# A change to a kernel

A Trainium2 kernel in raw Bass. Each change is traced through the code before it is run; then its result is given, and at the end why.

## The kernel

This version passes the check below. Lines that stand in the diff are not repeated here, as marked.

~~~python
from contextlib import ExitStack
import numpy as np
import concourse.bass as bass
from concourse import mybir
F32 = mybir.dt.float32
F32R = mybir.dt.float32r
I16 = mybir.dt.int16
I32 = mybir.dt.int32
ALU = mybir.AluOpType
ACT = mybir.ActivationFunctionType
P = 128
BATCH = 512
D = 128
TABLES = 26
SLOTS = TABLES + 1
# ... lines 16 to 36 stand in the diff
ROW_PITCH = 40
# ... lines 38 to 77 stand in the diff
        pairs_s = sb("pairs_s", [P, K_TILES, K_PAIRS])
        pairs = sb("pairs", [P, K_TILES, P])
        w_sb = sb("w_sb", [P, W_END])
        w1_sum = sb("w1_sum", [P, HID1])
        col_sb = sb("col_sb", [P, columns.shape[1]])
        h1 = sb("h1", [P, HID1 // P, P])
        h2 = sb("h2", [P, HID2 // P, P])
        table_load = sb("table_load", [1, 2])
        y_row = sb("y_row", [1, BATCH])
        prod = ctx.enter_context(nc.psum_tensor("prod", [P, MATMULS, SLOT_PITCH], F32))
        half_bank = [prod[:, h * MATMULS // 2:(h + 1) * MATMULS // 2, :].rearrange("p j g -> p (j g)")
                     for h in range(2)]
        bank = [ctx.enter_context(nc.psum_tensor(f"bank{i}", [P, 512], F32)) for i in range(6)]
        l1_bank = [bank[0], bank[1]]
        pt_bank = [bank[2], half_bank[0], half_bank[1]]
        y_bank = bank[2]
# ... lines 94 to 119 stand in the diff
        s_ready_act = sem("s_ready_act")
        s_ready_dve = sem("s_ready_dve")
        s_tr = sem("s_tr")
        s_pack = [sem(f"s_pack{g}") for g in range(NG)]
        s_prod = sem("s_prod")
        s_blk = sem("s_blk")
        s_wrap = sem("s_wrap")
        s_pick = [sem(f"s_pick{k}") for k in range(K_TILES)]
        s_ptr = sem("s_ptr")
        s_pair = [sem(f"s_pair{k}") for k in range(K_TILES)]
        s_l1 = sem("s_l1")
        s_h1_act = sem("s_h1_act")
        s_h1_dve = sem("s_h1_dve")
        s_l2 = sem("s_l2")
        s_h2_act = sem("s_h2_act")
        s_h2_dve = sem("s_h2_dve")
        s_l3 = sem("s_l3")
        s_y = sem("s_y")
        s_out = sem("s_out")
        blocks = inter_s[:, 0:SLOTS * ROW_PITCH].rearrange("s (g f) -> s g f", f=ROW_PITCH)
        def part_of(part, slots, r):
            n = n_rows[r] * D
            return part[:, r // 2 % slots, r % 2 * n:(r % 2 + 1) * n]
        def raw(r):
# ... lines 144 to 159 stand in the diff
            return rows.rearrange("s (g f) -> s g f", g=K_ROWS)[:, :, 0:HALF]
        def picked(k):
            return pairs_s[:, k, :].rearrange("s (g f) -> s g f", g=K_ROWS)
        def slots(first, n):
# ... lines 164 to 173 stand in the diff
            return (slots(first, n), known[:, first:first + n, t * P:(t + 1) * P].rearrange(
                "d f (q j) -> d q j f", q=QUADS))
# ... lines 176 to 204 stand in the diff
        @block.gpsimd
        def _(pool):
            nc.gpsimd.memset(ident[:], 0.0).then_inc(s_zero, 1)
            pool.wait_ge(s_zero, 1)
# ... lines 209 to 264 stand in the diff
                    if g >= T_BANKS:
                        pe.wait_ge(s_pack[g - T_BANKS], p + 1)
# ... lines 267 to 279 stand in the diff
                                        weights[:, n * P:(n + 1) * P], x,
                                        start=(weights is w1_sum and n % 2 == 0), stop=last,
                                        skip_group_check=True)
            def dense_part(samples):
                for n in range(HID1 // P):
# ... lines 285 to 292 stand in the diff
            for r in range(SPREAD):
                nc.tensor.matmul(id_bank[r][:], row_of[:, r, :], id_exact[:], start=True, stop=True
# ... lines 295 to 312 stand in the diff
                for i in range(MATMULS):
                    for q in range(QUADS):
                        x = xT[:, i, q, 0:SLOTS]
                        mm = nc.tensor.matmul(prod[SLOT_PITCH * q:SLOT_PITCH * q + SLOTS, i, 0:SLOTS], x, x,
                                              start=True, stop=True)
                mm.then_inc(s_prod, 1)
                turn_next(p, (0, 1))
                for k in range(K_TILES):
                    pe.wait_ge(s_pick[k], p)
                    if k == 0:
                        pe.wait_ge(s_y, p)
                    nc.tensor.transpose(pt_bank[k][0:K_PAIRS, 0:P], pairs_s[:, k, :],
                                        ident[:]).then_inc(s_ptr, 1)
                pe.wait_ge(s_pair[0], p)
                for n in range(HID1 // P):
                    layer1(n, w1_pairs(0), pairs[0:K_PAIRS, 0, :], False)
                for n in range(HID1 // P):
                    for k in range(1, K_TILES):
                        if n == 0:
                            pe.wait_ge(s_pair[k], p)
# ... lines 333 to 339 stand in the diff
                        for c in (2 * half, 2 * half + 1):
                            first = W2 + c * HID2 + m * P
                            mm = nc.tensor.matmul(l2_bank[m][:, 0:P], w_sb[:, first:first + P], h1[:, c, :],
# ... lines 343 to 359 stand in the diff
                                          h2[:, m, :], start=(m == 0), stop=(m == HID2 // P - 1))
                mm.then_inc(s_l3, 1)
        @block.vector
# ... lines 363 to 428 stand in the diff
                if t >= 1:
                    dve.wait_ge(s_pick[1], t)
                for rows in (slice(0, K_ROWS), slice(K_ROWS, SLOTS)):
                    nc.vector.transpose(blocks[:, rows, 0:MATMULS],
                                        prod[:, :, rows].rearrange("p j g -> p g j")).then_inc(s_blk, 1)
                dve.wait_ge(s_blk, 2 * t + 2)
                nc.vector.tensor_copy(blocks[:, SLOTS - HALF:SLOTS, SLOTS:SLOTS + HALF],
                                      blocks[:, SLOTS - HALF:SLOTS, 0:HALF]).then_inc(s_wrap, 1)
                dve.wait_ge(s_wrap, t + 1)
                nc.vector.tensor_copy(picked(2), partners(2)).then_inc(s_pick[2], 1)
                if more:
# ... lines 440 to 448 stand in the diff
                    h = nc.vector.tensor_scalar(h1[:, n, :], l1_bank[1][:, (n - 2) * P:(n - 1) * P],
                                                col_sb[:, B1 + n:B1 + n + 1], 0.0, ALU.add, ALU.max)
                h.then_inc(s_h1_dve, 1)
                if more:
                    pack_group(t + 1, 2)
# ... lines 454 to 518 stand in the diff
                    if k == 0:
                        act.wait_ge(s_blk, 2 * t + 1)
                    else:
                        act.wait_ge(s_wrap, t + 1)
                    nc.scalar.copy(picked(k), partners(k)).then_inc(s_pick[k], 1)
                for k in (0, 1):
                    act.wait_ge(s_ptr, t * K_TILES + k + 1)
# ... lines 526 to 552 stand in the diff
    import concourse.bacc as bacc
    from concourse.bass_utils import run_bass_kernel_spmd
    tables = [np.asarray(inputs[f"tbl_{f}"]) for f in range(TABLES)]
    by_size = sorted(range(TABLES), key=lambda f: tables[f].shape[0])
    small = by_size[:RESIDENT]
    large = sorted(by_size[RESIDENT:])
    feature = [0] + [f + 1 for f in small + large]
    def padded(a, rows):
        return np.pad(a, ((0, rows - a.shape[0]), (0, 0)))
    per_part = {f: -(-tables[f].shape[0] // P) for f in small}
    resident = {f: padded(tables[f], P * per_part[f]) for f in small}
    row_of = {}
    for a in range(SLOTS):
        for b in range(a + 1, SLOTS):
            row_of[a, b] = D + len(row_of)
    order = []
    for g in range(SLOTS):
        for k in range(1, HALF + 1):
            a, b = feature[g], feature[(g + k) % SLOTS]
            order.append(row_of[min(a, b), max(a, b)])
    w1 = np.asarray(inputs["W_top1"])
    w2 = np.asarray(inputs["W_top2"])
    pair_rows = w1[order].reshape(K_TILES, K_PAIRS, HID1)
    ids = np.asarray(inputs["ids"])
    per_tile = ids.reshape(TILES, P, TABLES)
    columns = [np.asarray(inputs[name]).reshape(-1, P).T for name in ("b_top1", "b_top2", "W_top3")]
# ... lines 579 to 591 stand in the diff
        "columns": np.concatenate(columns + row_id, axis=1),
    }
    nc = bacc.Bacc("TRN2", target_bir_lowering=False, num_devices=1)
    sent, aps = {}, {}
    for name, a in arrays.items():
        a = np.ascontiguousarray(a)
# ... lines 598 to 606 stand in the diff
~~~

## The check

Each version is built for the chip and then run in the instruction-level simulator with its race detector on. The run must end, and the outputs must be finite and agree with the reference within bounds. A version can fail by a data race, a semaphore race, a deadlock, NaN or inf, wrong values, a read of memory that it has not written, or a refusal by the build. The simulator fills memory that was never written with NaN and refuses most reads of bytes that still belong to an earlier tile.

## Change 1, to the kernel above

~~~diff
--- before.py
+++ after.py
@@ -16,21 +16,19 @@
 SLOT_PITCH = 32
 HID1, HID2 = 512, 256
 TILES = BATCH // P
-EARLY, LATE = 8, 4
-RESIDENT = EARLY + LATE
+RESIDENT = 11
 GATHERED = TABLES - RESIDENT
-COLUMNS = LATE + GATHERED
-FIRST_SLOT = 1 + EARLY
-FIRST_GROUPS = [(0, 4), (4, 4), (8, 4), (12, 4), (16, 2)]
-LATER_GROUPS = [(4, 4), (8, 4), (12, 3), (15, 2), (17, 1)]
-NG = 5
+FIRST_SLOT = 1 + RESIDENT
+GROUPS = [(0, 4), (4, 4), (8, 4), (12, 3)]
+NG = len(GROUPS)
 T_BANKS = 3
-PAIRS = [(r, r + 1) for r in range(0, RESIDENT, 2)]
-EARLY_PAIRS = EARLY // 2
+PAIRS = [tuple(range(r, min(r + 2, RESIDENT))) for r in range(0, RESIDENT, 2)]
 RAW_PAIRS = 3
 SPLIT_PAIRS = 2
 MASKS = 6
+PIECE = 4
 AHEAD = 3
+ON_ACT = [0, 2, 1, 0, 0, 0]
 QUADS = 4
 MATMULS = P // QUADS
 HALF = (SLOTS - 1) // 2
@@ -38,40 +36,38 @@
 K_ROWS = 9
 K_PAIRS = K_ROWS * HALF
 K_TILES = SLOTS // K_ROWS
-EARLY_GROUPS = [[0], [1], [2, 3], []]
 SPREAD = 6
-MASKS_AHEAD = 3
-WARM_UP, WARM_KEEP = 2, 4
+WARM_UP, WARM_KEEP = 4, 2
 KNOWN_ON_DVE = 6
 B1, B2, W3, ROW_ID = 0, HID1 // P, HID1 // P + HID2 // P, HID1 // P + 2 * (HID2 // P)
 W1D, W1P, W2, W_END = 0, 2 * HID1, (2 + K_TILES) * HID1, (2 + K_TILES) * HID1 + (HID1 // P) * HID2
-def build(nc, dense_t, ids, spread_ids, other_ids, early, late, gathered, weights, columns, out):
-    n_rows = [a.shape[1] // (2 * D) for a in early for _ in range(2)] + [t.shape[0] // P for t in late]
-    assert all(n_rows[a] == n_rows[b] for a, b in PAIRS)
+def build(nc, dense_t, ids, spread_ids, other_ids, resident, gathered, weights, columns, out):
+    n_rows = [a.shape[1] // (len(p) * D) for a, p in zip(resident, PAIRS) for _ in p]
     kinds = sorted(set(n_rows))
     row_id = {n: ROW_ID + sum(kinds[:i]) for i, n in enumerate(kinds)}
     most = max(n_rows)
-    first_step = [sum(n_rows[a] for a, _ in PAIRS[:b]) for b in range(len(PAIRS) + 1)]
-    single = n_rows[0]
-    assert AHEAD <= single and 2 * MASKS > single
-    def masks_to(step):
-        return step + min(step, single)
+    first_step = [sum(n_rows[p[0]] for p in PAIRS[:b]) for b in range(len(PAIRS) + 1)]
+    pieces = n_rows[0] // PIECE
+    assert n_rows[0] == n_rows[1] == pieces * PIECE
+    def made_on_dve(b, k):
+        return first_step[b] + k + 1 - sum(ON_ACT[:b + 1])
     with ExitStack() as ctx:
         def sb(name, shape, dt=F32):
             return ctx.enter_context(nc.sbuf_tensor(name, shape, dt))
         def sem(name):
             return ctx.enter_context(nc.semaphore(name))
         ids_sb = sb("ids_sb", [P, ids.shape[1]], I32)
-        emb = sb("emb", [P, COLUMNS + GATHERED, D])
+        emb = sb("emb", [P, 2 * GATHERED, D])
         ident = sb("ident", [P, P])
         table = sb("table", [P, RAW_PAIRS, 2 * most * D])
         high = sb("high", [P, SPLIT_PAIRS, 2 * most * D], F32R)
         low = sb("low", [P, SPLIT_PAIRS, 2 * most * D], F32R)
         ids_h = sb("ids_h", [P, RESIDENT, BATCH], I16)
         id_rows = sb("id_rows", [SPREAD, BATCH], I16)
-        id_exact = sb("id_exact", [SPREAD, BATCH], F32R)
-        row_of = sb("row_of", [SPREAD, SPREAD, P], F32R)
+        id_exact = sb("id_exact", [P, BATCH], F32R)
+        row_of = sb("row_of", [P, SPREAD, P], F32R)
         mask = sb("mask", [P, MASKS, 2, BATCH], F32R)
+        apart = sb("apart", [P, 2, BATCH], I16)
         known = sb("known", [D, 1 + RESIDENT, BATCH])
         xT = sb("xT", [D, MATMULS, QUADS, SLOT_PITCH])
         inter_s = sb("inter_s", [P, SLOTS * (ROW_PITCH + 1) + 1])
@@ -94,26 +90,33 @@
         t_bank = [bank[3], bank[4], bank[5]]
         l2_bank = half_bank
         id_bank = l1_bank + t_bank + [y_bank]
-        look_banks = [l1_bank, half_bank, l1_bank, half_bank, [t_bank[0], t_bank[2]], half_bank]
+        look_banks = [l1_bank, half_bank] * 3
         s_ids = sem("s_ids")
+        s_warm = sem("s_warm")
         s_spread_ids = sem("s_spread_ids")
         s_other_ids = sem("s_other_ids")
+        s_id_zero = sem("s_id_zero")
         s_id_exact = sem("s_id_exact")
         s_row_of = sem("s_row_of")
         s_spread = sem("s_spread")
         s_ids_h = sem("s_ids_h")
-        s_table = [sem(f"s_table{i}") for i in range(1 + len(PAIRS))]
+        s_ids_h_dve = sem("s_ids_h_dve")
+        s_piece = [sem(f"s_piece{i}") for i in range(2 * pieces)]
+        s_table = {b: sem(f"s_table{b}") for b in range(1, len(PAIRS))}
         s_dense = sem("s_dense")
         s_w = sem("s_w")
         s_col = sem("s_col")
-        s_gather_first = [sem(f"s_gather_first{g}") for g in range(NG)]
         s_gather = [[sem(f"s_gather{i}_{g}") for g in range(NG)] for i in range(2)]
         s_first = sem("s_first")
         s_zero = sem("s_zero")
         s_ident = sem("s_ident")
         s_w1sum = sem("s_w1sum")
         s_mask = sem("s_mask")
+        s_apart = sem("s_apart")
+        s_mask_act = sem("s_mask_act")
         s_used = sem("s_used")
+        s_high_piece = sem("s_high_piece")
+        s_low_piece = sem("s_low_piece")
         s_high = sem("s_high")
         s_low = sem("s_low")
         s_known = sem("s_known")
@@ -144,16 +147,19 @@
             return part_of(table, RAW_PAIRS, r)
         def split(part, r):
             return part_of(part, SPLIT_PAIRS, r)
-        def samples(b):
-            return slice(0 if b < EARLY_PAIRS else P, BATCH)
+        def piece(part, i):
+            n = PIECE * D
+            return part(i % 2)[:, i // 2 * n:(i // 2 + 1) * n]
+        def raw_piece(i):
+            n = PIECE * D
+            first = (i % 2 * n_rows[0] + i // 2 * PIECE) * D
+            return resident[0][:, first:first + n]
         def looked(r):
-            n = BATCH - samples(r // 2).start
-            return look_banks[r // 2][r % 2][:, 0:n]
-        def made(step, b):
-            return mask[:, step % MASKS, :, samples(b)]
-        def made_single(r, k):
-            i = r * single + k
-            return mask[:, i // 2 % MASKS, i % 2, :]
+            return look_banks[r // 2][r % 2][:, 0:BATCH]
+        def made(step):
+            return mask[:, step % MASKS, :, :]
+        def spread_by_act(r):
+            return r + (r == 0)
         def partners(k):
             first = (ROW_PITCH + 1) * K_ROWS * k + 1
             rows = inter_s[:, first:first + K_ROWS * (ROW_PITCH + 1)]
@@ -164,10 +170,8 @@
             return xT[:, :, :, first:first + n].rearrange("d j q f -> d q j f")
         def group_bank(g):
             return t_bank[g % T_BANKS]
-        def groups(t):
-            return LATER_GROUPS if t else FIRST_GROUPS
         def pack(t, g):
-            first, n = groups(t)[g]
+            first, n = GROUPS[g]
             return (slots(FIRST_SLOT + first, n),
                     group_bank(g)[:, 0:n * P].rearrange("d (f q j) -> d q j f", f=n, q=QUADS))
         def pack_known(t, first, n):
@@ -176,29 +180,27 @@
         def pack_looked(r):
             return (slots(1 + r, 1), looked(r)[:, 0:P].rearrange("d (f q j) -> d q j f", f=1, q=QUADS))
         def keep_looked(r):
-            return known[:, 1 + r, samples(r // 2)], looked(r)
+            return known[:, 1 + r, :], looked(r)
         def rows(t, c):
-            return emb[:, c if t % 2 == 0 else COLUMNS - LATE + c, :]
+            return emb[:, t % 2 * GATHERED + c, :]
         def w1_pairs(k):
             return w_sb[0:K_PAIRS, W1P + k * HID1:W1P + (k + 1) * HID1]
         block = ctx.enter_context(nc.Block())
         @block.sync
         def _(sp):
             sp.dma_start(ids_sb[:], ids).then_inc(s_ids, 16)
-            n = single * D
-            for r in range(2):
-                sp.dma_start(raw(r), early[0][:, r * n:(r + 1) * n]).then_inc(s_table[r], 16)
-            for b in range(1, EARLY_PAIRS):
+            for i in range(2 * pieces):
+                sp.dma_start(piece(raw, i), raw_piece(i)).then_inc(s_piece[i], 16)
+            for b in range(1, len(PAIRS)):
                 if b == RAW_PAIRS:
                     sp.dma_start(ids_h[:, SPREAD:, :], other_ids.partition_broadcast(P)).then_inc(s_other_ids, 16)
                     sp.dma_start(known[:, 0, :], dense_t).then_inc(s_dense, 16)
-                    sp.wait_ge(s_low, 2)
-                sp.dma_start(table[:, b % RAW_PAIRS, 0:2 * n_rows[2 * b] * D], early[b]).then_inc(s_table[1 + b], 16)
-            sp.dma_start(w_sb[:], weights).then_inc(s_w, 16)
-            for r in range(EARLY, RESIDENT):
-                sp.wait_ge(s_low, 2 * (r // 2 - RAW_PAIRS) + 2)
-                sp.dma_start(raw(r), late[r - EARLY].rearrange("(p k) d -> p (k d)", p=P)
-                             ).then_inc(s_table[1 + r // 2], 16)
+                    sp.wait_ge(s_low_piece, 2 * pieces)
+                elif b > RAW_PAIRS:
+                    sp.wait_ge(s_low, 2 * (b - RAW_PAIRS))
+                sp.dma_start(table[:, b % RAW_PAIRS, 0:resident[b].shape[1]], resident[b]).then_inc(s_table[b], 16)
+                if b == RAW_PAIRS:
+                    sp.dma_start(w_sb[:], weights).then_inc(s_w, 16)
             sp.wait_ge(s_y, 1 + TILES)
             sp.dma_start(out.rearrange("b o -> o b"), y_row[:]).then_inc(s_out, 16)
             sp.wait_ge(s_out, 16)
@@ -209,56 +211,95 @@
             nc.gpsimd.affine_select(out=ident[:], in_=ident[:], compare_op=ALU.not_equal, fill=1.0, base=0,
                                     pattern=[[-1, P]], channel_multiplier=1).then_inc(s_ident, 1)
             pool.wait_ge(s_ids, 16)
+            def hold(t, i):
+                if (t, i) == (1, 0):
+                    pool.wait_ge(s_used, first_step[2])
+                if (t, i) == (1, 8):
+                    pool.wait_ge(s_used, first_step[3] + 2)
+                if (t, i) == (2, 0):
+                    pool.wait_ge(s_used, first_step[4] + 3)
+                if (t, i) == (2, 6):
+                    pool.wait_ge(s_used, first_step[5] + 3)
+                if (t, i) == (2, 10):
+                    pool.wait_ge(s_prod, 1)
+                if (t, i) == (3, 0):
+                    pool.wait_ge(s_l1, 2)
+                if (t, i) == (3, 4):
+                    pool.wait_ge(s_prod, 2)
+                if (t, i) == (3, 9):
+                    pool.wait_ge(s_l1, 4)
+                if (t, i) == (3, 13):
+                    pool.wait_ge(s_prod, 3)
             for t in range(TILES):
-                column = COLUMNS + (t - 1) * GATHERED - LATE if t else 0
-                for g, (first, n) in enumerate(groups(t)):
+                for g, (first, n) in enumerate(GROUPS):
                     if t >= 2:
-                        turned = [h for h, (c, m) in enumerate(groups(t - 2)) if c < first + n]
-                        pool.wait_ge(s_tr, NG * (t - 2) + turned[-1] + 1)
+                        pool.wait_ge(s_tr, NG * (t - 2) + g + 1)
                     for c in range(first, first + n):
+                        hold(t, c)
+                        i = t * GATHERED + c
                         nc.gpsimd.indirect_dma_start(
                             out=rows(t, c), out_offset=None, in_=gathered[c],
-                            in_offset=bass.IndirectOffsetOnAxis(ap=ids_sb[:, column + c:column + c + 1], axis=0),
-                        ).then_inc(s_gather[t % 2][g] if t else s_gather_first[g], 16)
+                            in_offset=bass.IndirectOffsetOnAxis(ap=ids_sb[:, i:i + 1], axis=0),
+                        ).then_inc(s_gather[t % 2][g], 16)
         @block.tensor
         def _(pe):
+            def upper(r, k):
+                nc.tensor.matmul(looked(r), split(high, r)[:, k * D:(k + 1) * D], made(k)[:, r, :],
+                                 start=(k == 0), stop=False)
+            def lower(r, k):
+                return nc.tensor.matmul(looked(r), split(low, r)[:, k * D:(k + 1) * D], made(k)[:, r, :],
+                                        start=False, stop=(k == n_rows[r] - 1))
             def look_up_first():
-                for r in range(2):
-                    pe.wait_ge(s_high, r + 1)
-                    for k in range(single):
-                        pe.wait_ge(s_mask, r * single + k + 1)
-                        nc.tensor.matmul(looked(r), split(high, r)[:, k * D:(k + 1) * D], made_single(r, k),
-                                         start=(k == 0), stop=False)
-                        if k == AHEAD - 1:
-                            pe.wait_ge(s_low, r + 1)
-                        for i in range(0 if k == AHEAD - 1 else k, k + 1) if k >= AHEAD - 1 else ():
-                            nc.tensor.matmul(looked(r), split(low, r)[:, i * D:(i + 1) * D], made_single(r, i),
-                                             start=False, stop=(i == single - 1)).then_inc(s_used, 1)
+                for i in range(pieces):
+                    first = i * PIECE
+                    ahead = range(first, first + (AHEAD if i == 0 else 1))
+                    for r in PAIRS[0]:
+                        pe.wait_ge(s_high_piece, 2 * i + r + 1)
+                        for k in ahead:
+                            if r == 0:
+                                pe.wait_ge(s_mask, k + 1)
+                            upper(r, k)
+                    for r in PAIRS[0]:
+                        pe.wait_ge(s_low_piece, 2 * i + r + 1)
+                        for k in ahead:
+                            mm = lower(r, k)
+                            if r == 1:
+                                mm.then_inc(s_used, 1)
+                    for k in range(first + len(ahead), first + PIECE):
+                        pe.wait_ge(s_mask, k + 1)
+                        for r in PAIRS[0]:
+                            upper(r, k)
+                        for r in PAIRS[0]:
+                            mm = lower(r, k)
+                        mm.then_inc(s_used, 1)
             def look_up(b):
                 n = n_rows[2 * b]
                 for k in range(n):
                     step = first_step[b] + k
-                    pe.wait_ge(s_mask, masks_to(step + 1))
-                    if k == 0:
-                        pe.wait_ge(s_high, 2 * b + 2)
-                    for r in PAIRS[b]:
-                        for part in (high, low):
-                            if k == 0 and part is low:
-                                pe.wait_ge(s_low, r + 1)
+                    if k < ON_ACT[b]:
+                        pe.wait_ge(s_mask_act, sum(ON_ACT[:b]) + k + 1)
+                    else:
+                        pe.wait_ge(s_mask, made_on_dve(b, k))
+                    for part, s_part in ((high, s_high), (low, s_low)):
+                        for r in PAIRS[b]:
+                            if k == 0:
+                                pe.wait_ge(s_part, r - 1)
                             mm = nc.tensor.matmul(looked(r), split(part, r)[:, k * D:(k + 1) * D],
-                                                  made(step, b)[:, r % 2, :],
+                                                  made(step)[:, r % 2, :],
                                                   start=(k == 0 and part is high),
                                                   stop=(k == n - 1 and part is low))
                     mm.then_inc(s_used, 1)
             def turn(t, g):
-                first, n = groups(t)[g]
+                first, n = GROUPS[g]
                 for i in range(n):
                     mm = nc.tensor.transpose(group_bank(g)[:, i * P:(i + 1) * P], rows(t, first + i), ident[:])
                 mm.then_inc(s_tr, 1)
             def turn_first(g):
                 if g >= T_BANKS:
                     pe.wait_ge(s_pack[g - T_BANKS], 1)
-                pe.wait_ge(s_gather_first[g], 16 * FIRST_GROUPS[g][1])
+                else:
+                    pe.wait_ge(s_ids_h, spread_by_act(id_bank.index(t_bank[g])))
+                pe.wait_ge(s_gather[0][g], 16 * GROUPS[g][1])
                 turn(0, g)
             def turn_next(p, some):
                 def bank_free(g):
@@ -267,13 +308,13 @@
                 with nc.tensor.If(p == 2):
                     for g in some:
                         bank_free(g)
-                        pe.wait_ge(s_gather[0][g], 16 * LATER_GROUPS[g][1])
+                        pe.wait_ge(s_gather[0][g], 32 * GROUPS[g][1])
                         turn(2, g)
                 with nc.tensor.Else():
                     with nc.tensor.If(p < TILES):
                         for g in some:
                             bank_free(g)
-                            pe.wait_ge(s_gather[1][g], (p + 1) * (8 * LATER_GROUPS[g][1]))
+                            pe.wait_ge(s_gather[1][g], (p + 1) * (8 * GROUPS[g][1]))
                             turn(1, g)
             def layer1(n, weights, x, last):
                 return nc.tensor.matmul(l1_bank[n // 2][:, (n % 2) * P:(n % 2 + 1) * P],
@@ -285,8 +326,8 @@
                     layer1(n, w1_sum, known[:, 0, samples], False)
             def keep_busy(n):
                 for _ in range(n):
-                    nc.tensor.matmul(half_bank[1][:, 0:P], ident[:], ident[:], start=True, stop=True)
-            pe.wait_ge(s_ident, 1)
+                    nc.tensor.matmul(half_bank[1][:, 0:P], pairs[:, 0, :], pairs[:, 0, :], start=True, stop=True)
+            pe.wait_ge(s_warm, 1)
             keep_busy(WARM_UP)
             pe.wait_ge(s_row_of, 1)
             pe.wait_ge(s_id_exact, 1)
@@ -295,18 +336,17 @@
                                  ).then_inc(s_spread, 1)
             keep_busy(WARM_KEEP)
             look_up_first()
-            pe.wait_ge(s_ids_h, SPREAD)
-            for b in range(EARLY_PAIRS):
+            pe.wait_ge(s_ident, 1)
+            for b in range(1, len(PAIRS)):
+                if b <= NG:
+                    turn_first(b - 1)
                 if b >= 2:
                     pe.wait_ge(s_known, 2 * b - 2)
-                if b >= 1:
-                    look_up(b)
-                for g in EARLY_GROUPS[b]:
-                    turn_first(g)
-            pe.wait_ge(s_known, 6)
+                look_up(b)
+            pe.wait_ge(s_known, 2 * len(PAIRS) - 2)
+            pe.wait_ge(s_ids_h, spread_by_act(SPREAD - 1))
             pe.wait_ge(s_w1sum, 1)
             dense_part(slice(0, P))
-            turn_first(NG - 1)
             with nc.tensor.Fori(1, TILES + 1) as p:
                 pe.wait_ge(s_ready_act, p)
                 pe.wait_ge(s_ready_dve, p)
@@ -333,7 +373,7 @@
                         mm = layer1(n, w1_pairs(k), pairs[0:K_PAIRS, k, :], k == K_TILES - 1)
                     if n % 2:
                         mm.then_inc(s_l1, 1)
-                turn_next(p, (2, 3))
+                turn_next(p, (2,))
                 for half in range(2):
                     pe.wait_ge((s_h1_act, s_h1_dve)[half], p)
                     for m in range(HID2 // P):
@@ -343,17 +383,9 @@
                                                   start=(c == 0), stop=(c == HID1 // P - 1))
                         if half == 1:
                             mm.then_inc(s_l2, 1)
+                turn_next(p, (3,))
                 with nc.tensor.If(p < TILES):
                     dense_part(bass.ds((p % TILES) * P, P))
-                turn_next(p, (4,))
-                with nc.tensor.If(p == 1):
-                    pe.wait_ge(s_pack[2], 2)
-                    pe.wait_ge(s_pack[3], 2)
-                    pe.wait_ge(s_h2_act, 1)
-                    pe.wait_ge(s_h2_dve, 1)
-                    for b in range(EARLY_PAIRS, len(PAIRS)):
-                        look_up(b)
-                    pe.wait_ge(s_known, 8)
                 for m in range(HID2 // P):
                     pe.wait_ge((s_h2_act, s_h2_dve)[m], p)
                     mm = nc.tensor.matmul(y_bank[0:1, 0:P], col_sb[:, W3 + m:W3 + m + 1],
@@ -363,66 +395,63 @@
         def _(dve):
             def pack_group(t, g):
                 dve.wait_ge(s_tr, t * NG + g + 1)
-                nc.vector.tensor_copy(*pack(t, g)).then_inc(s_ready_dve if g == 4 and t != 1 else s_pack[g], 1)
-            def mask_first(r, k):
-                i = r * single + k
-                if i >= 2 * MASKS:
-                    dve.wait_ge(s_used, i - 2 * MASKS + 1)
-                row = row_id[single] + k
-                nc.vector.tensor_scalar(made_single(r, k), ids_h[:, r, :], col_sb[:, row:row + 1], None,
-                                        ALU.is_equal).then_inc(s_mask, 1)
+                nc.vector.tensor_copy(*pack(t, g)).then_inc(s_ready_dve if g == 2 else s_pack[g], 1)
             def make_mask(b, k):
                 step = first_step[b] + k
                 if step >= MASKS:
-                    dve.wait_ge(s_used, masks_to(step - MASKS + 1))
-                row = row_id[n_rows[2 * b]] + k
-                nc.vector.tensor_scalar(made(step, b), ids_h[:, 2 * b:2 * b + 2, samples(b)],
-                                        col_sb[:, row:row + 1], None, ALU.is_equal).then_inc(s_mask, 1)
+                    dve.wait_ge(s_used, step - MASKS + 1)
+                row, n = row_id[n_rows[2 * b]] + k, len(PAIRS[b])
+                nc.vector.tensor_scalar(made(step)[:, 0:n, :], ids_h[:, 2 * b:2 * b + n, :], col_sb[:, row:row + 1], None,
+                                        ALU.is_equal).then_inc(s_mask, 1)
             def lower_part(r):
                 b = r // 2
                 if b >= SPLIT_PAIRS:
-                    dve.wait_ge(s_used, masks_to(first_step[b - SPLIT_PAIRS + 1]))
-                dve.wait_ge(s_high, r + 1)
+                    dve.wait_ge(s_used, first_step[b - SPLIT_PAIRS + 1])
+                dve.wait_ge(s_high, r - 1)
                 nc.vector.tensor_tensor(split(low, r), raw(r), split(high, r).bitcast(F32),
                                         ALU.subtract).then_inc(s_low, 1)
-            def take_and_keep_last(b):
-                dve.wait_ge(s_used, masks_to(first_step[b + 1]))
-                nc.vector.tensor_copy(*pack_looked(2 * b))
-                kept = nc.vector.tensor_copy(*keep_looked(2 * b))
-                if b >= EARLY_PAIRS:
-                    kept.then_inc(s_ready_dve, 1)
+            def lower_pieces(i):
+                for j in (2 * i, 2 * i + 1):
+                    dve.wait_ge(s_high_piece, j + 1)
+                    nc.vector.tensor_tensor(piece(lambda r: split(low, r), j), piece(raw, j),
+                                            piece(lambda r: split(high, r), j).bitcast(F32),
+                                            ALU.subtract).then_inc(s_low_piece, 1)
+            nc.vector.memset(pairs[:, 0, :], 1.0).then_inc(s_warm, 1)
             nc.vector.memset(table_load[:], 0.0).then_inc(s_first, 1)
+            nc.vector.memset(id_exact[:].bitcast(F32), 0.0).then_inc(s_id_zero, 1)
             dve.wait_ge(s_ident, 1)
-            nc.vector.tensor_copy(row_of[:], ident[0:SPREAD, 0:SPREAD].unsqueeze(2).to_broadcast([SPREAD, SPREAD, P])
+            nc.vector.tensor_copy(row_of[:], ident[:, 0:SPREAD].unsqueeze(2).to_broadcast([P, SPREAD, P])
                                   ).then_inc(s_row_of, 1)
             dve.wait_ge(s_spread_ids, 16)
-            nc.vector.tensor_copy(id_exact[:], id_rows[:]).then_inc(s_id_exact, 1)
+            dve.wait_ge(s_id_zero, 1)
+            nc.vector.tensor_copy(id_exact[0:SPREAD, :], id_rows[:]).then_inc(s_id_exact, 1)
+            dve.wait_ge(s_spread, 2)
+            nc.vector.tensor_copy(ids_h[:, 1, :], id_bank[1][:]).then_inc(s_ids_h_dve, 1)
             dve.wait_ge(s_col, 16)
-            for r in range(2):
-                dve.wait_ge(s_ids_h, r + 1)
-                for k in range(single):
-                    mask_first(r, k)
-                    if k == AHEAD - 1:
-                        lower_part(r)
-            for b in range(1, EARLY_PAIRS):
-                if 2 * b < SPREAD:
-                    dve.wait_ge(s_ids_h, 2 * b + 2)
+            dve.wait_ge(s_ids_h, 1)
+            dve.wait_ge(s_ids_h_dve, 1)
+            for k in range(AHEAD):
+                make_mask(0, k)
+            lower_pieces(0)
+            make_mask(0, AHEAD)
+            lower_pieces(1)
+            for k in range(AHEAD + 1, n_rows[0]):
+                make_mask(0, k)
+            for b in range(1, len(PAIRS)):
+                if PAIRS[b][-1] < SPREAD:
+                    dve.wait_ge(s_ids_h, spread_by_act(PAIRS[b][-1]))
                 else:
                     dve.wait_ge(s_other_ids, 16)
+                if b == RAW_PAIRS:
                     dve.wait_ge(s_w, 16)
                     nc.vector.tensor_tensor(w1_sum[:], w_sb[:, W1D:W1D + HID1], w_sb[:, W1D + HID1:W1D + 2 * HID1],
                                             ALU.add).then_inc(s_w1sum, 1)
-                for k in range(n_rows[2 * b]):
+                for r in PAIRS[b]:
+                    lower_part(r)
+                for k in range(ON_ACT[b], n_rows[2 * b]):
                     make_mask(b, k)
-                    if k in (0, 1):
-                        lower_part(2 * b + k)
-            late_masks = [(b, k) for b in range(EARLY_PAIRS, len(PAIRS)) for k in range(n_rows[2 * b])]
-            lower_part(EARLY)
-            lower_part(EARLY + 1)
-            for b, k in late_masks[:MASKS_AHEAD]:
-                make_mask(b, k)
-            take_and_keep_last(EARLY_PAIRS - 1)
-            pack_group(0, 4)
+            dve.wait_ge(s_used, first_step[-1])
+            nc.vector.tensor_copy(*pack_looked(RESIDENT - 1)).then_inc(s_ready_dve, 1)
             for t in range(TILES):
                 more = t + 1 < TILES
                 dve.wait_ge(s_prod, t + 1)
@@ -440,9 +469,9 @@
                     pack_group(t + 1, 0)
                 dve.wait_ge(s_ptr, t * K_TILES + 3)
                 nc.vector.tensor_copy(pairs[0:K_PAIRS, 2, :], pt_bank[2][0:K_PAIRS, 0:P]).then_inc(s_pair[2], 1)
-                if t == 0:
-                    lower_part(EARLY + 2)
-                elif more:
+                if more:
+                    if t == 0:
+                        dve.wait_ge(s_ready_act, 1)
                     nc.vector.tensor_copy(*pack_known(t + 1, 0, KNOWN_ON_DVE))
                 dve.wait_ge(s_l1, t * 2 + 2)
                 for n in (2, 3):
@@ -454,65 +483,74 @@
                 dve.wait_ge(s_l2, t * 2 + 2)
                 nc.vector.tensor_scalar(h2[:, 1, :], l2_bank[1][:, 0:P], col_sb[:, B2 + 1:B2 + 2], 0.0,
                                         ALU.add, ALU.max).then_inc(s_h2_dve, 1)
-                if more:
-                    pack_group(t + 1, 4)
-                if t == 0:
-                    for i, (b, k) in enumerate(late_masks[MASKS_AHEAD:]):
-                        make_mask(b, k)
-                        if i == 2:
-                            lower_part(EARLY + 3)
-                    take_and_keep_last(len(PAIRS) - 1)
         @block.scalar
         def _(act):
             def pack_group(t, g):
                 act.wait_ge(s_tr, t * NG + g + 1)
-                nc.scalar.copy(*pack(t, g)).then_inc(s_ready_act if g == 3 and t >= 2 else s_pack[g], 1)
+                nc.scalar.copy(*pack(t, g)).then_inc(s_ready_act if g == 3 and t else s_pack[g], 1)
             def keep(b):
-                act.wait_ge(s_used, masks_to(first_step[b + 1]))
+                act.wait_ge(s_used, first_step[b + 1])
                 for r in PAIRS[b]:
                     nc.scalar.copy(*keep_looked(r)).then_inc(s_known, 1)
-            def take_and_keep_last(b):
-                act.wait_ge(s_used, masks_to(first_step[b + 1]))
-                nc.scalar.copy(*pack_looked(2 * b + 1))
-                nc.scalar.copy(*keep_looked(2 * b + 1)).then_inc(s_ready_act, 1)
             def upper_parts(b):
                 if b >= SPLIT_PAIRS:
-                    act.wait_ge(s_used, masks_to(first_step[b - SPLIT_PAIRS + 1]))
+                    act.wait_ge(s_used, first_step[b - SPLIT_PAIRS + 1])
+                act.wait_ge(s_table[b], 16)
                 for r in PAIRS[b]:
-                    if b == 0:
-                        act.wait_ge(s_table[r], 16)
-                    else:
-                        act.wait_ge(s_table[1 + b], 16 if b < EARLY_PAIRS else 32)
                     nc.scalar.copy(split(high, r), raw(r)).then_inc(s_high, 1)
-            def spread_row(r):
+            def upper_pieces():
+                for j in range(2 * pieces):
+                    act.wait_ge(s_piece[j], 16)
+                    nc.scalar.copy(piece(lambda r: split(high, r), j), piece(raw, j)).then_inc(s_high_piece, 1)
+            def make_mask(b, k):
+                if PAIRS[b][-1] < SPREAD:
+                    act.wait_ge(s_ids_h, spread_by_act(PAIRS[b][-1]))
+                else:
+                    act.wait_ge(s_other_ids, 16)
+                step = first_step[b] + k
+                made_here = sum(ON_ACT[:b]) + k
+                act.wait_ge(s_used, step - MASKS + 1)
+                if made_here:
+                    act.wait_ge(s_mask_act, made_here)
+                row = row_id[n_rows[2 * b]] + k
+                nc.scalar.activation(apart[:], ids_h[:, 2 * b:2 * b + 2, :], ACT.Abs,
+                                     bias=col_sb[:, row:row + 1], scale=-1.0).then_inc(s_apart, 1)
+                act.wait_ge(s_apart, made_here + 1)
+                nc.scalar.activation(made(step), apart[:], ACT.Relu, bias=1.0, scale=-1.0
+                                     ).then_inc(s_mask_act, 1)
+            def bring_ids(r):
                 act.wait_ge(s_spread, r + 1)
                 nc.scalar.copy(ids_h[:, r, :], id_bank[r][:]).then_inc(s_ids_h, 1)
+            act.dma_start(id_rows[:], spread_ids).then_inc(s_spread_ids, 16)
             act.dma_start(col_sb[:], columns).then_inc(s_col, 16)
-            act.dma_start(id_rows[:], spread_ids).then_inc(s_spread_ids, 16)
             act.wait_ge(s_first, 1)
             nc.scalar.activation(table_load[0:1, 1:2], table_load[0:1, 0:1], ACT.Relu).then_inc(s_y, 1)
             act.wait_ge(s_col, 16)
-            for r in range(2):
-                spread_row(r)
-            upper_parts(0)
-            for r in range(2, SPREAD):
-                spread_row(r)
+            bring_ids(0)
+            upper_pieces()
+            bring_ids(2)
+            bring_ids(3)
+            make_mask(1, 0)
             upper_parts(1)
+            make_mask(1, 1)
+            bring_ids(4)
+            bring_ids(5)
             keep(0)
             upper_parts(2)
             pack_group(0, 0)
-            keep(1)
-            upper_parts(3)
-            pack_group(0, 1)
-            keep(2)
-            upper_parts(4)
-            pack_group(0, 2)
-            pack_group(0, 3)
+            make_mask(2, 0)
+            for b in range(1, len(PAIRS) - 2):
+                keep(b)
+                upper_parts(b + 2)
+                pack_group(0, b)
             act.wait_ge(s_dense, 16)
-            act.wait_ge(s_known, 6)
-            nc.scalar.copy(*pack_known(0, 0, 1 + EARLY - 2))
-            take_and_keep_last(EARLY_PAIRS - 1)
-            upper_parts(5)
+            act.wait_ge(s_known, 8)
+            nc.scalar.copy(*pack_known(0, 0, 9))
+            keep(4)
+            act.wait_ge(s_known, 10)
+            nc.scalar.copy(*pack_known(0, 9, 2))
+            act.wait_ge(s_used, first_step[-1])
+            nc.scalar.copy(*keep_looked(RESIDENT - 1)).then_inc(s_ready_act, 1)
             for t in range(TILES):
                 more = t + 1 < TILES
                 for k in (0, 1):
@@ -526,27 +564,19 @@
                     nc.scalar.copy(pairs[0:K_PAIRS, k, :], pt_bank[k][0:K_PAIRS, 0:P]).then_inc(s_pair[k], 1)
                 if more:
                     pack_group(t + 1, 1)
-                if t == 0:
-                    act.wait_ge(s_ready_dve, 1)
-                    nc.scalar.copy(*pack_known(1, 0, EARLY - 2))
-                elif more:
+                    if t == 0:
+                        act.wait_ge(s_ready_act, 1)
                     nc.scalar.copy(*pack_known(t + 1, KNOWN_ON_DVE, 1 + RESIDENT - KNOWN_ON_DVE))
                 act.wait_ge(s_l1, t * 2 + 1)
                 for n in (0, 1):
                     h = nc.scalar.activation(h1[:, n, :], l1_bank[0][:, n * P:(n + 1) * P], ACT.Relu,
                                              bias=col_sb[:, B1 + n:B1 + n + 1])
                 h.then_inc(s_h1_act, 1)
-                if more:
-                    pack_group(t + 1, 3)
                 act.wait_ge(s_l2, t * 2 + 1)
                 nc.scalar.activation(h2[:, 0, :], l2_bank[0][:, 0:P], ACT.Relu,
                                      bias=col_sb[:, B2:B2 + 1]).then_inc(s_h2_act, 1)
-                if t == 0:
-                    nc.scalar.copy(*pack_known(1, EARLY - 2, 3))
-                    keep(EARLY_PAIRS)
-                    act.wait_ge(s_known, 8)
-                    nc.scalar.copy(*pack_known(1, 1 + EARLY, LATE - 2))
-                    take_and_keep_last(len(PAIRS) - 1)
+                if more:
+                    pack_group(t + 1, 3)
                 act.wait_ge(s_l3, t + 1)
                 nc.scalar.copy(y_row[0:1, t * P:(t + 1) * P], y_bank[0:1, 0:P]).then_inc(s_y, 1)
 def kernel(**inputs):
@@ -579,13 +609,11 @@
     row_id = [np.arange(P * n, dtype=np.float32).reshape(P, n) for n in sorted(set(per_part.values()))]
     arrays = {
         "dense_t": np.asarray(inputs["r_dense_features"]).T,
-        "ids": np.concatenate([per_tile[0][:, small[EARLY:] + large]] + [per_tile[t][:, large] for t in range(1, TILES)],
-                              axis=1),
+        "ids": np.concatenate([per_tile[t][:, large] for t in range(TILES)], axis=1),
         "spread_ids": ids[:, small[:SPREAD]].T.astype(np.int16),
         "other_ids": ids[:, small[SPREAD:]].T.astype(np.int16),
-        **{f"early{b}": np.concatenate([resident[f].reshape(P, -1) for f in small[2 * b:2 * b + 2]], axis=1)
-           for b in range(EARLY_PAIRS)},
-        **{f"late{i}": resident[f] for i, f in enumerate(small[EARLY:])},
+        **{f"resident{b}": np.concatenate([resident[small[r]].reshape(P, -1) for r in pair], axis=1)
+           for b, pair in enumerate(PAIRS)},
         **{f"tbl_{f}": tables[f] for f in large},
         "weights": np.concatenate([w1[:D], w1[w1.shape[0] - D:]] + [padded(k, P) for k in pair_rows]
                                   + list(w2.reshape(-1, P, HID2)), axis=1),
@@ -598,9 +626,8 @@
         sent[f"in_{name}"] = a
         aps[name] = nc.dram_tensor(f"in_{name}", a.shape, mybir.dt.from_np(a.dtype), kind="ExternalInput").ap()
     out = nc.dram_tensor("out_y", (BATCH, 1), F32, kind="ExternalOutput").ap()
-    late = [aps[f"late{i}"] for i in range(LATE)]
     build(nc, aps["dense_t"], aps["ids"], aps["spread_ids"], aps["other_ids"],
-          [aps[f"early{b}"] for b in range(EARLY_PAIRS)], late, late + [aps[f"tbl_{f}"] for f in large],
+          [aps[f"resident{b}"] for b in range(len(PAIRS))], [aps[f"tbl_{f}"] for f in large],
           aps["weights"], aps["columns"], out)
     r = run_bass_kernel_spmd(nc, [sent], core_ids=[0])
     return r.results[0]["out_y"]
~~~

### Trace

1. The diff, hunk by hunk.
- Constants: RESIDENT 11, GROUPS 4+4+4+3, NG 4, PAIRS with a last single `(10,)`, PIECE, ON_ACT.
- Setup: `pieces`, `made_on_dve`, `emb` of 30 columns, `id_exact`/`row_of` on 128 partitions, new `apart`.
- Semaphores: `look_banks` only l1/half; new s_warm, s_id_zero, s_ids_h_dve, s_piece, s_apart, s_mask_act, s_high_piece, s_low_piece.
- Helpers and sync: `piece`, `raw_piece`, `spread_by_act`; tables loaded by piece, then by pair.
- Pool: `hold`, one gather layout.
- PE: pieced first look-up, all pairs before the tile loop, turns moved.
- DVE and ACT: masks split between them, id row 1 on DVE, last row shared.
- Host: arrays renamed, 15 gathered tables.

2. Shapes. FIRST_SLOT is 12 and the groups cover 0..14, so slots 12..26 fill 27. `ids` has 15 columns per tile, matching `i = t * GATHERED + c`. Row 10 sits in table slot 5%3=2, first half; `resident[5]` is a single table, and its mask is `[:, 0:1, :]` against `ids_h[:, 10:11, :]`. The old equal-size assertion already held for these pairs. SBUF: `apart` adds 2 KiB per partition, while known and emb lose 2 KiB and 1 KiB and ids_h 1 KiB. `id_exact` and `row_of` gain partitions, not bytes per partition. No growth.

3. Pieces. `lower_pieces(0)` and `(1)` make sense only for two pieces. The old asserts required fewer than 12 rows and the new one a multiple of 4; the table sizes are not printed. With 8, raw_piece starts at 0, 1024, 512, 1536 columns, matching `piece(raw, i)`. Does the first look-up stall? DVE makes masks 0..2, low pieces 0 and 1, mask 3, low pieces 2 and 3, masks 4..7. PE takes uppers 0..2, then lows at s_low_piece 1 and 2, giving s_used 3. Mask 6 needs s_used 1. Step 7 ends at s_used 8. It moves on.

4. Id spreading. Does PE overwrite an id bank before it is read? Banks 0 and 1 are first rewritten after s_mask 1, and DVE makes that mask only after s_ids_h 1 and s_ids_h_dve 1. t_bank[0..2] have indices 2, 3, 4, and ACT counts rows 0,2,3,4,5 as 1..5, so the waits 2, 3, 4 name the right rows. y_bank is covered by the wait for 5 before dense_part. In id_exact, the memset is waited with s_id_zero before rows 0..5 are overwritten; the other 122 rows multiply zero by zero, both written.

5. ACT masks. `make_mask(1, 0)` is step 8, slot 2, and waits s_used 3: step 2's last lower. Step 9 waits 4. `apart` is rewritten only after s_mask_act reaches made_here, and read after s_apart. Abs(row - id), then Relu(1 - that) gives 1 only at equality. PE wants s_mask_act 1, 2 for pair 1 and 3 for pair 2. DVE's first mask of pair 1 is k=2: made_on_dve = 8+2+1-2 = 9, its ninth. Correct.

6. Splits. s_high now counts rows from 2, so row r needs r-1; row 10 needs 9 and rows 2..10 are nine. SP reuses slot 0 after s_low_piece 4, slot 1 after s_low 2, slot 2 after s_low 4. Each low waited for its high, so both readers have finished.

7. Start-up cycles. ACT: keep(0), upper 2, pack 0, mask (2,0), then keep(b), upper b+2, pack b for b=1..3. Look-up 2 needs s_known 2 and s_high 4, both before keep(2). Look-up 3 needs known 4, look-up 4 known 6 and turn_first(3), which needs s_pack[0] at 1. Look-up 5 needs known 8 from keep(3). DVE's lower_part(6) waits s_used first_step[2] and ACT's upper 3; neither depends on a later DVE item. No cycle.

8. Dense read. PE's dense_part reads known row 0 with no s_dense wait of its own. It waits s_known 10; the last two increments come from keep(4), after `act.wait_ge(s_dense, 16)`. Covered, as is keep(4)'s read of l1_bank.

9. Tile loop. Tile 1 is packed by DVE group 0 (s_pack[0] to 2), ACT group 1, DVE group 2 (s_ready_dve to 2), ACT group 3 (s_ready_act to 2). PE's turn of group 3 at p=1 wants s_pack[0] 2, already supplied before DVE's h1. Bank t_bank[0] is reused at the next p only after s_ready_act. Known rows for tile 1 are guarded on both engines by `wait_ge(s_ready_act, 1)`. The last tile issues no packs, and PE skips turns at p=4.

10. Gathers. Tile 2 rewrites tile 0's columns after s_tr g+1; tile 3 after 4+g+1. Tile 2's group 2 holds for s_prod 1 at p=1 and is needed at p=2. Tile 3's column 13 holds for s_prod 3, which PE posts at p=3 before needing group 3. Waits 16n, 32n and (p+1)·8n match. No increment for tile 2 can precede PE's tile 0 wait.

11. The warm-up. `pairs[:, 0, :]` is set to 1.0 before s_warm; ACT later rewrites its 117 rows only after s_ptr, posted by PE after those matmuls. Transposes using ident come after s_ident.

12. Last row. DVE `pack_looked(10)` and ACT `keep_looked(10)` both wait s_used first_step[-1] and both read half_bank[0], with nothing ordering them. Is that a conflict? They write different memory (xT and known), so the values cannot depend on order. The Trainium skill's PSUM page says ScalarE and VectorE reads of one bank and quadrant at once raise PSUM_COLLISION on hardware. The old tail had the two engines on different banks. Whether the simulator counts two reads is not visible in the code; a data race in the ordinary sense needs a write.

13. PE's next writes to half_bank, prod at p=1, wait both s_ready_act 1 and s_ready_dve 1, so the writer is ordered behind both readers.

14. Weighing: counts, slots and waits agree throughout. The riskiest new access is step 12's pair of reads; the s_ready waits close it against writes, but not against each other. If anything fails, that bank conflict comes first. Since both are reads, a pass is the likelier forecast.

Verdict before the run: it passes the check (chance of passing: 66 in 100).

### Result

The version failed with a data race.

~~~text
PsumBankConflict: PSUM bank conflict (core 0): Activation READ(prod) and the earlier DVE READ(prod) both use PSUM bank 0, partitions 0-31, and nothing orders them: the earlier instruction is DVE instruction #70 and engine Activation is only synchronized with DVE instructions through #69.
Prior Instruction I-1009 : DVE TensorCopy wait:S[s_used]>=52 out=[dt.float32@xT_set+11:[[4096, 128], [32, 4], [128, 32]]] in=[dt.float32@prod_set:[[1024, 128], [1, 128]]]  update:S[s_ready_dve]++1
Current Instruction I-1174 : ACT TensorCopy wait:S[s_used]>=52 out=[dt.float32@known_set+5632:[[6144, 128], [1, 512]]] in=[dt.float32@prod_set:[[1024, 128], [1, 512]]]  update:S[s_ready_act]++1
~~~

## Trying a fix

Step 12 found it: DVE #70, `pack_looked(RESIDENT - 1)`, and ACT I-1174, `keep_looked(RESIDENT - 1)`, share prod's bank 0 on the same `s_used` count, 52. The repair must order these reads; `s_ready_dve` already marks the DVE read's completion, so ACT can wait for 1.

~~~diff
--- before.py
+++ after.py
@@ -551,4 +551,5 @@
             nc.scalar.copy(*pack_known(0, 9, 2))
             act.wait_ge(s_used, first_step[-1])
+            act.wait_ge(s_ready_dve, 1)
             nc.scalar.copy(*keep_looked(RESIDENT - 1)).then_inc(s_ready_act, 1)
             for t in range(TILES):
~~~

The DVE copy now completes before ACT opens bank 0. It waits on nothing that follows ACT's new wait, so no cycle forms. The second `s_ready_dve` increment follows PE's wait for `s_ready_act`, hence this wait, so the count is safe. In the printed tile loop the two engines' PSUM accesses use separate banks or are ordered through PE. The remaining risk is a later conflict in the tile loop or in left-out lines that this stop hid. Chance of passing: 85 in 100.

The patched version passed the check.

The run confirms that ordering ACT's last copy before its tile loop behind DVE's removes the conflict and that no other fault stops the patched version in this check; it was not run on a chip. The patch cures the fault. It gives up only the overlap of these two reads of bank 0, which had to go, and keeps the rest of the change. ACT's own wait on `s_used` remains and is now implied.

## Why change 1 failed

The deciding rule, from the message and the Trainium skill's PSUM page alike: two engines on one bank and quadrant must be ordered, reads included. Before the change, `take_and_keep_last` gave each engine its own row, and so its own bank of the pair.

The fault is also one that a chip would meet if the reads overlapped: the page gives measurements of such reads, with `PSUM_COLLISION`, status 1004 and mostly wrong data returned. This kernel on a chip: not run.

The trace in hindsight. Step 12 found the very pair and named the bank, then dismissed it: "They write different memory (xT and known), so the values cannot depend on order", and "a data race in the ordinary sense needs a write". The PSUM page it cited says that colliding reads mostly return wrong data, so on a chip the values can depend on timing, and the check reports the bank conflict as a data race. Step 14 rightly says that the `s_ready` waits do not order the two reads against each other, and names that conflict as the first suspect; its false step is to forecast a pass "since both are reads".

Step 12's remark about the old tail holds: DVE read `pack_looked(2 * b)` and ACT `pack_looked(2 * b + 1)`. The new `PAIRS` ends in a single row, so the split by row became a split by copy on one bank. The two equal `s_used` waits showed it before the run. The patched version adds the missing order with the semaphore that DVE's copy already raised.

To carry over. When a change leaves one PSUM result to be copied out by two engines, list every engine that accesses that bank in the same 32-partition quadrant and require an ordering between them, reads included; different destinations and equal waits on the producer give none.
